# A change to a kernel

A Trainium2 kernel in raw Bass. Each change is traced through the code before it is run; then its result is given, and at the end why.

## The inputs

From the reference program:

~~~python
kernel_name = 'mk_early_fusion_d2_tok_img256_r4_1aaf5f'
~~~

The reference program's inputs, by name, type and shape:

~~~text
x: float32 [4, 1, 1024, 64]
txt: float32 [4, 32, 64]
L0_tok_d_gamma_batched: float32 [1024, 1024]
L0_tok_Wq: float32 [64, 64]
L0_tok_bq: float32 [64]
L0_tok_Wk: float32 [64, 64]
L0_tok_bk: float32 [64]
L0_tok_Wv: float32 [64, 64]
L0_tok_bv: float32 [64]
L0_tok_Wo: float32 [64, 64]
L0_tok_bo: float32 [64]
L0_tok_prelu_a: float32 []
L0_attn_Wq: float32 [64, 256]
L0_attn_Wk: float32 [64, 256]
L0_attn_Wv: float32 [64, 256]
L0_attn_Wo: float32 [256, 64]
L0_attn_bo: float32 [64]
L0_ffn_weight: float32 [1, 8, 64, 64]
L0_ffn_proj_w: float32 [8, 64]
L0_ffn_proj_b: float32 [8]
L0_ffn_scale: float32 [1, 1, 64]
L1_attn_Wq: float32 [64, 64]
L1_attn_Wk: float32 [64, 64]
L1_attn_Wv: float32 [64, 64]
L1_ffn_W_gat: float32 [64, 16]
L1_ffn_att_src: float32 [4, 4]
L1_ffn_att_dst: float32 [4, 4]
L1_ffn_b_gat: float32 [16]
L1_ffn_ln_gamma: float32 [16]
L1_ffn_ln_beta: float32 [16]
L1_ffn_W1: float32 [4, 64, 128]
L1_ffn_b1: float32 [4, 128]
L1_ffn_W2: float32 [4, 128, 64]
L1_ffn_b2: float32 [4, 64]
L1_ffn_edge_index: int32 [2, 262144]
~~~

## The kernel

This version passes the check below. Parts that the changes do not touch are left out, as marked.

~~~python
from contextlib import ExitStack
import numpy as np
import concourse.bass as bass
from concourse import mybir
F32 = mybir.dt.float32
BF16 = mybir.dt.bfloat16
I32 = mybir.dt.int32
ALU = mybir.AluOpType
ACT = mybir.ActivationFunctionType
X = mybir.AxisListType.X
B, T, TXT, D = 4, 1024, 32, 64
S = T + TXT
N = B * S
P = 128
NT = N // P
CH = 352
NCH = S // CH
HEADS, HD = 8, 32
GH = 4
SB = (S + P - 1) // P
# ... lines 21 to 25 left out
EC = N_EDGES // P
FE = 4
HE = FE * FE
CHN = HE + FE
GC = 16
CAP = 160
LO, HI = 64, N // 64
CB = 128
# ... lines 34 to 39 left out
def settle(eng):
    eng.nop(nofuse=True)
class Arena:
    def __init__(self, tensor):
        self.tensor, self.at = tensor, 0
    def take(self, parts, cols, dtype=F32):
        words = cols if dtype != BF16 else (cols + 1) // 2
        words = (words + 7) // 8 * 8
        ap = self.tensor[0:parts, self.at:self.at + words]
        self.at += words
        assert self.at <= self.tensor.shape[1], self.at
        if dtype != F32:
            ap = ap.bitcast(dtype)
        return ap[:, 0:cols]
def build(nc, a, c):
    ctx = ExitStack()
    def sem(name):
        return ctx.enter_context(nc.semaphore(name))
    def sbuf(name, parts, cols, dtype=F32):
        return ctx.enter_context(nc.sbuf_tensor(name, [parts, cols], dtype))
    ident = sbuf("ident", P, P)
# ... lines 61 to 66 left out
    weights = sbuf("weights", P, 2048)
    arena = sbuf("arena", P, 37800)
    ps = ctx.enter_context(nc.psum_tensor("ps", [P, 8, 512], F32))
# ... lines 70 to 74 left out
    m = dict(edge_keys=edge_keys, edge_picked=edge_picked, edge_digits=edge_digits, h=h, xhat=xhat, nc=nc, a=a, c=c, sem=sem, ident=ident, identb=identb, h3=h3, xh3=xh3, xT=xT, dT=dT,
             stats=stats, weights=weights, arena=arena, ps=ps, ctx=ctx)
# ... lines 77 to 82 left out
def gated_attention(m):
    nc, a, sem, ps, dT, ident = m["nc"], m["a"], m["sem"], m["ps"], m["dT"], m["ident"]
    ar = Arena(m["arena"])
    NB = T // P
    TH = 512
    gn = ar.take(P, NB * T)
    gT = ar.take(P, NB * T)
    xn = ar.take(P, NB * D)
    xb = ar.take(D + 1, T)
    q, k = ar.take(D + 1, T), ar.take(D + 1, T)
    v = ar.take(P, NB * D)
    NP = 4
    p = [ar.take(P, TH) for _ in range(NP)]
    ret = [ar.take(D + 1, TH) for _ in range(2)]
    y = ar.take(D, TH)
    yn = ar.take(D, TH)
    txt = ar.take(P, D)
    keys, picked, m8 = ar.take(P, EC), ar.take(P, CAP), ar.take(P, 8)
    src, dst, shi, dhi = (ar.take(P, EC, I32) for _ in range(4))
    digits = ar.take(P, 2 * EC, BF16)
    near, tmp = m["h"][:, 0:EC], m["xhat"][:, 0:EC]
    edges_in, edge_step, sort_step, edges_out = (sem("a_" + s) for s in ("edges_in", "edge_step", "sort_step", "edges_out"))
    RB = CAP // 8 // B
    w = m["weights"]
    wq, wk, wv, wo = (w[0:D + 1, D * i:D * i + D] for i in range(4))
    bo, pa = w[0:D, 4 * D:4 * D + 1], w[0:D, 4 * D + 1:4 * D + 2]
    ident_in, loaded, gamma_in, x_in = sem("a_ident_in"), sem("a_loaded"), sem("a_gamma_in"), sem("a_x_in")
    ones = sem("a_ones")
    g_turned, g_kept, t_turned, t_kept = sem("a_g_turned"), sem("a_g_kept"), sem("a_t_turned"), sem("a_t_kept")
    prep, prep_slots = sem("a_prep"), sem("a_prep_slots")
    scores, gated, summed = sem("a_scores"), sem("a_gated"), sem("a_summed")
    ret_kept, y_made, y_kept, y_step = sem("a_ret_kept"), sem("a_y_made"), sem("a_y_kept"), sem("a_y_step")
    g3 = gn.rearrange("p (k t) -> p k t", k=NB)
    gT3 = gT.rearrange("p (k t) -> p k t", k=NB)
    v3 = v.rearrange("p (k d) -> p k d", k=NB)
    EDGE_STEPS = 16
    with nc.Block() as block:
        @block.sync
        def _(sp):
            sp.dma_start(ident[:], m["c"]["ident"]).then_inc(ident_in, 16)
            sp.dma_start(m["identb"][:], m["c"]["identb"]).then_inc(ident_in, 16)
            e = a["L1_ffn_edge_index"].rearrange("s (p e) -> s p e", p=P)
            sp.dma_start(src, e[0]).then_inc(edges_in, 16)
            sp.dma_start(dst, e[1]).then_inc(edges_in, 16)
            gsrc = a["L0_tok_d_gamma_batched"].rearrange("(k p) s -> p k s", p=P)
            for n in range(4):
                sp.dma_start(g3[:, 2 * n:2 * n + 2, :], gsrc[:, 2 * n:2 * n + 2, :]).then_inc(gamma_in, 16)
            for wt, name, bias in ((wq, "L0_tok_Wq", "L0_tok_bq"), (wk, "L0_tok_Wk", "L0_tok_bk"),
                                    (wv, "L0_tok_Wv", "L0_tok_bv")):
                sp.dma_start(wt[0:D], a[name]).then_inc(loaded, 16)
                sp.dma_start(wt[D:D + 1], a[bias].rearrange("(o d) -> o d", o=1)).then_inc(loaded, 16)
            sp.dma_start(wo[0:D], a["L0_tok_Wo"]).then_inc(loaded, 16)
            sp.dma_start(bo, a["L0_tok_bo"].rearrange("(d o) -> d o", o=1)).then_inc(loaded, 16)
            sp.dma_start(pa, a["L0_tok_prelu_a"].rearrange("(o d) -> o d", o=1).broadcast_to([D, 1])).then_inc(loaded, 16)
            sp.dma_start(txt, a["txt"].rearrange("b t d -> (b t) d")).then_inc(loaded, 16)
            xsrc = a["x"].rearrange("b o (k p) d -> b p (o k) d", p=P)
            with sp.Fori(0, B) as b:
                sp.wait_ge(prep, 8 * b + 1)
                settle(sp)
                sp.dma_start(xn.rearrange("p (k d) -> p k d", k=NB),
                             xsrc[bass.ds(b, 1)].rearrange("b p k d -> p (b k) d")).then_inc(x_in, 16)
            sp.wait_ge(edge_step, EDGE_STEPS)
            sp.wait_ge(sort_step, 3 * RB * B)
            sp.dma_start(m["edge_digits"], digits).then_inc(edges_out, 16)
            sp.dma_start(m["edge_keys"], keys).then_inc(edges_out, 16)
            sp.dma_start(m["edge_picked"], picked).then_inc(edges_out, 16)
            sp.wait_ge(edges_out, 48)
        @block.tensor
# ... lines 151 to 158 stand in the diff
                if n >= 4:
                    pe.wait_ge(g_kept, n - 3)
# ... lines 161 to 166 stand in the diff
            with pe.Fori(0, B) as b:
                pe.wait_ge(x_in, 16 * b + 16)
                for n in range(2):
                    pe.wait_ge(prep_slots, 8 * b + n + 1)
                    settle(pe)
                    for i in range(4):
                        last = pe.transpose(ps[0:D, 6 + n, P * i:P * i + P], xn[:, D * (4 * n + i):D * (4 * n + i) + D], ident[:])
                    last.then_inc(prep, 1)
                pe.wait_ge(prep_slots, 8 * b + 2 + 2)
                for n in range(2, 6):
                    pe.wait_ge(prep_slots, 8 * b + n + 1)
                    wt, th = (wq, wk)[(n - 2) // 2], n % 2
                    pe.matmul(ps[0:D, 6 + n % 2, :], wt, xb[:, TH * th:TH * th + TH], start=True, stop=True).then_inc(prep, 1)
# ... lines 180 to 186 left out
                def score(n):
                    th, j = n // NB, n % NB
                    pe.wait_ge(gated, 16 * b + n + 1)
                    pe.matmul(ps[:, n % 4, :], k[:, P * j:P * j + P], q[:, TH * th:TH * th + TH],
                              start=True, stop=True).then_inc(scores, 1)
                def weigh(n):
                    th, j = n // NB, n % NB
                    pe.wait_ge(gated, 16 * b + n + 1 + 4)
                    if j == 0:
                        pe.wait_ge(y_kept, 2 * b + th + 1)
                    pe.matmul(ps[0:D, 4 + th, :], v3[:, j, :], p[n % NP], start=(j == 0), stop=(j == NB - 1)).then_inc(summed, 1)
                def project(th):
                    pe.wait_ge(ret_kept, 2 * b + th + 1)
                    settle(pe)
                    pe.matmul(ps[0:D, 4 + th, :], wo, ret[th], start=True, stop=True).then_inc(y_made, 1)
                score(0)
                score(1)
                for n in range(2 * NB):
                    if n + 2 < 2 * NB:
                        score(n + 2)
                    weigh(n)
                    if n == NB + 1:
                        project(0)
# ... lines 210 to 223 stand in the diff
                    act.wait_ge(prep, 8 * b + n + 1 + 1)
                    bank = ps[:, 6 + n % 2, :]
                    if n < 2:
                        dst, src = xb[0:D, TH * n:TH * n + TH], bank[0:D]
                    elif n < 6:
                        dst, src = (q, k)[(n - 2) // 2][0:D, TH * (n % 2):TH * (n % 2) + TH], bank[0:D]
                    else:
                        dst, src = v[:, 4 * D * (n - 6):4 * D * (n - 6) + 4 * D], bank[:, 0:4 * D]
                    act.activation(dst, src, ACT.Copy).then_inc(prep_slots, 1)
                for th in range(2):
                    act.wait_ge(summed, 16 * b + NB * (th + 1) + 4)
                    act.activation(ret[th][0:D], ps[0:D, 4 + th, :], ACT.Copy).then_inc(ret_kept, 1)
        @block.vector
        def _(dve):
# ... lines 238 to 267 left out
            with dve.Fori(0, B) as b:
                def finish(th):
                    n = 3 * (2 * b + th)
                    dve.wait_ge(y_made, 2 * b + th + 1)
                    dve.tensor_scalar(y, ps[0:D, 4 + th, :], bo, None, ALU.add).then_inc(y_step, 1)
# ... lines 273 to 275 left out
                    dve.scalar_tensor_tensor(dT[:, bass.ds(b * S + TH * th, TH)], y, 0.0, yn, ALU.max, ALU.add).then_inc(y_step, 1)
                    dve.wait_ge(y_step, n + 3)
                    dve.sem_inc(y_kept, 1)
                def sort(n):
# ... lines 280 to 283 left out
                    if part == 0:
                        if r > 0:
                            dve.wait_ge(sort_step, done)
                            settle(dve)
# ... lines 288 to 291 left out
                    else:
                        dve.wait_ge(sort_step, done)
                        settle(dve)
                        dve.match_replace(out=keys, in_to_replace=m8, in_values=keys, imm_value=NONE).then_inc(sort_step, 1)
                for n in range(2 * NB):
                    th, j = n // NB, n % NB
                    dve.wait_ge(scores, 16 * b + n + 1)
                    dve.wait_ge(summed, 16 * b + n + 1)
                    dve.tensor_tensor(p[n % NP], ps[:, n % 4, :], gT3[:, j, TH * th:TH * th + TH], ALU.mult).then_inc(gated, 1)
                    sort(n)
                    if n == NB + 3:
                        finish(0)
                finish(1)
def norm(m, r, loads):
    nc, sem, ps, dT, ident, h3, xh3, xT = (m[k] for k in ("nc", "sem", "ps", "dT", "ident", "h3", "xh3", "xT"))
# ... lines 307 to 312 left out
    quads = [range(4 * g, min(4 * g + 4, NT)) for g in range((NT + 3) // 4)]
    NG, NQ = len(groups), len(quads)
# ... lines 315 to 318 left out
    with nc.Block() as block:
# ... lines 320 to 323 left out
        def _(pe):
            for g, tiles in enumerate(groups):
                for i, t in enumerate(tiles):
                    last = pe.transpose(ps[:, g, D * i:D * i + D], dT[:, P * t:P * t + P], ident[0:D, 0:D])
                last.then_inc(turned, 1)
            for g, tiles in enumerate(quads):
                pe.wait_ge(step, s0 + STEPS - (2 if tiles[-1] < MID else 0))
                if g >= 3:
                    pe.wait_ge(kept, NQ * r + g - 2)
                for i, t in enumerate(tiles):
                    last = pe.transpose(ps[0:D, 5 + g % 3, P * i:P * i + P], xh3[:, t, :], ident[:])
# ... lines 335 to 370 left out
        def _(act):
# ... lines 372 to 377 left out
            for g, tiles in enumerate(quads):
                lo, n = P * tiles[0], P * len(tiles)
                act.wait_ge(back, NQ * r + g + 1)
                act.activation(xT[0:D, lo:lo + n], ps[0:D, 5 + g % 3, 0:n], ACT.Copy).then_inc(kept, 1)
def softmax_attention(m):
    nc, a, c, sem, ps, dT, xT = (m[k] for k in ("nc", "a", "c", "sem", "ps", "dT", "xT"))
    ar = Arena(m["arena"])
    identb, ident = m["identb"], m["ident"]
# ... lines 386 to 407 left out
    loaded, set_up = sem("b_loaded"), sem("b_set_up")
# ... lines 409 to 424 left out
    def split_unit(eng, u):
        for n in range(2):
            hi, mid, lo = parts[n]
            at = 8 * u + 4 * n
            eng.wait_ge(taken_act, NPJ * u + 3 * n + 3)
            if not (isinstance(u, int) and u == 0):
                eng.wait_ge(parts_out, 96 * u)
            settle(eng)
            eng.tensor_copy(hi, qk[n]).then_inc(split, 1)
            eng.wait_ge(split, at + 1)
            settle(eng)
            eng.tensor_tensor(qk[n], qk[n], hi, ALU.subtract).then_inc(split, 1)
            eng.wait_ge(split, at + 2)
            settle(eng)
            eng.tensor_copy(mid, qk[n]).then_inc(split, 1)
            eng.wait_ge(split, at + 3)
            settle(eng)
            eng.tensor_tensor(lo, qk[n], mid, ALU.subtract).then_inc(split, 1)
# ... lines 443 to 450 left out
    with nc.Block() as block:
        @block.sync
        def _(sp):
            sp.dma_start(mask_kq, c["mask_kq"]).then_inc(loaded, 16)
            sp.dma_start(mask_qk, c["mask_qk"]).then_inc(loaded, 16)
            for g in range(2):
                sp.dma_start(k1[g][96:102], c["bias_k"][:, GH * g:GH * g + GH]).then_inc(loaded, 16)
                sp.dma_start(q1[g][96:100], c["bias_q"][:, GH * g:GH * g + GH]).then_inc(loaded, 16)
# ... lines 459 to 521 left out
        def _(pe):
# ... lines 523 to 537 left out
            def maxima(u, g, n, use):
                if n == NM - 1:
                    pe.wait_ge(maxed, u + 1)
                    settle(pe)
                    pe.transpose(ps[0:GH * SB, bank(use), 0:P], mc, ident[:]).then_inc(projected, 1)
# ... lines 543 to 629 left out
            for n in range(FIRST):
# ... lines 631 to 635 left out
                if n == 2 * NPJ:
                    pe.wait_ge(loaded, 16 * 6)
# ... lines 638 to 647 left out
        def _(act):
# ... lines 649 to 652 left out
            def take(u, n, use, count):
                act.wait_ge(projected, count + 1)
                if n == 0 or n == 3:
                    if not (isinstance(u, int) and u == 0):
                        act.wait_ge(split, 8 * u - 8 + (4 if n == 0 else 8))
                if n == 6 and not (isinstance(u, int) and u == 0):
                    act.wait_ge(second_in, 112 * u)
                if n < 6:
                    dst = qk[n // 3][:, CH * (n % 3):CH * (n % 3) + CH]
                    act.activation(dst, ps[:, bank(use), 0:CH], ACT.Copy, scale=(HD ** -0.5, 1.0)[n // 3]).then_inc(taken_act, 1)
                elif n < 8:
                    act.activation(vs[:, 3 * P * (n - 6):3 * P * (n - 5)], ps[:, bank(use), 0:3 * P], ACT.Copy).then_inc(taken_act, 1)
                else:
                    act.activation(vs[:, 6 * P:8 * P], ps[:, bank(use), 0:2 * P], ACT.Copy)
                    act.activation(vs[0:rows(8), 8 * P:9 * P], ps[0:rows(8), bank(use), 2 * P:3 * P], ACT.Copy).then_inc(taken_act, 1)
# ... lines 668 to 692 left out
        def _(dve):
# ... lines 694 to 702 left out
            def take_max(u, n, use, count):
# ... lines 704 to 720 left out
                at = 3 * (SB * j + i) + k
                dve.reduce_max(mx[0:rows(i), at:at + 1], ps[0:rows(i), bank(use), 0:width], X).then_inc(taken_dve, 1)
            def empty_banks(u, g, ch, b):
# ... lines 724 to 727 left out
                at = 3 * (NCH * u + ch) + 1
# ... lines 729 to 731 left out
                dve.wait_ge(rec_made, at + 2)
                dve.sem_inc(acc_free, 1)
            def norm_chunk(u, g, ch):
                at = 3 * (NCH * u + ch) + 1
                out = oT[g][:, CH * ch:CH * ch + CH]
                dve.reciprocal(rec, rec).then_inc(rec_made, 1)
                dve.wait_ge(rec_made, at + 3)
# ... lines 739 to 762 left out
def binary_experts(m):
    nc, a, c, sem, ps, dT, xT, xh3 = (m[k] for k in ("nc", "a", "c", "sem", "ps", "dT", "xT", "xh3"))
    ar = Arena(m["arena"])
    identb = m["identb"]
    E, IN, OUT = 8, D, D
    NQ, NG = IN * E // P, IN // 4
# ... lines 769 to 783 left out
    loaded, w_in, wstep, w_placed, zeroed = sem("c_loaded"), sem("c_w_in"), sem("c_wstep"), sem("c_w_placed"), sem("c_zeroed")
    logits, gates, signs, made, turned, kept = (sem("c_" + s) for s in ("logits", "gates", "signs", "made", "turned", "kept"))
    sg3 = sg.rearrange("p (k d) -> p k d", d=D)
    g3 = gate.rearrange("p (k e) -> p k e", e=E)
    wl4 = wl.rearrange("p (g f i o) -> p g f i o", g=NG, f=2, i=2)
    def loads(sp):
        sp.dma_start(pw[0:D], a["L0_ffn_proj_w"]).then_inc(loaded, 16)
        sp.dma_start(pw[D:D + 1], a["L0_ffn_proj_b"].rearrange("(o e) -> o e", o=1)).then_inc(loaded, 16)
        sp.dma_start(sc, a["L0_ffn_scale"].rearrange("a b o -> o (a b)")).then_inc(loaded, 16)
        sp.dma_start(pair_sum, c["pair_sum"]).then_inc(loaded, 16)
        src = a["L0_ffn_weight"].rearrange("o e (g i) d -> i e (o g) d", i=4)
        for s in range(3):
            for i in range(4):
                at = 32 * s + E * i
                sp.dma_start(wf[at:at + E].rearrange("p (g d) -> p g d", g=NG), src[i]).then_inc(w_in, 16)
    norm(m, 1, loads)
    with nc.Block() as block:
        @block.sync
        def _(sp):
            sp.wait_ge(wstep, 5)
            sp.wait_ge(zeroed, 1)
            for s in range(3):
                for i in range(4):
                    at = 32 * s + E * i
                    sp.dma_start(wl4[at:at + E, :, i // 2, i % 2, :],
                                 wsplit[s][at:at + E].rearrange("p (g o) -> p g o", g=NG)).then_inc(w_placed, 16)
# ... lines 810 to 825 left out
        def _(pe):
            pe.wait_ge(loaded, 64)
# ... lines 828 to 840 left out
        def _(act):
            act.activation(sg3, xh3, ACT.Sign).then_inc(signs, 1)
            for t in range(NT):
                act.wait_ge(turned, t + 1)
                pb = ps[:, 1 + t % 3, :].bitcast(BF16)
                act.activation(aT[:, :, P * t:P * t + P], pb[:, 0:NQ * P].rearrange("p (q t) -> p q t", q=NQ),
                               ACT.Copy).then_inc(kept, 1)
        @block.vector
        def _(dve):
            dve.wait_ge(loaded, 64)
# ... lines 851 to 873 left out
    def wait_signed(eng, ck, n):
        if on_dve[n]:
            eng.wait_ge(sign_dve, ND * ck + ahead(n)[1] + 1 + ND)
        else:
            eng.wait_ge(sign_act, NA * ck + ahead(n)[0] + 1 + NA)
    def wait_free(eng, ck, n):
        eng.wait_ge(summed, PR * ck + n - NS + 1 + PR)
# ... lines 881 to 954 left out
def retention(m):
    nc, a, c, sem, ps, dT, xT = (m[k] for k in ("nc", "a", "c", "sem", "ps", "dT", "xT"))
    ar = Arena(m["arena"])
# ... lines 958 to 965 left out
    loaded, set_up, xb_in = sem("d_loaded"), sem("d_set_up"), sem("d_xb_in")
# ... lines 967 to 971 left out
    def loads(sp):
        for dst, name in ((wq, "Wq"), (wk, "Wk"), (wv, "Wv")):
            sp.dma_start(dst[0:D], a["L1_attn_" + name]).then_inc(loaded, 16)
        sp.dma_start(decay, c["decay"]).then_inc(loaded, 16)
    norm(m, 2, loads)
    with nc.Block() as block:
# ... lines 978 to 988 left out
        def _(pe):
            pe.wait_ge(loaded, 64)
# ... lines 991 to 1013 left out
            def weigh(b, par, n):
# ... lines 1015 to 1020 left out
                pe.matmul(ps[0:D, 4 + (NCH * par + ch) % 2, o:o + width], v[par][0:r, D * j:D * j + D],
                          p[(NTL * par + n) % NP][0:r, 0:width], start=(j == 0), stop=n in LAST_TILE,
                          skip_group_check=True).then_inc(summed, 1)
# ... lines 1024 to 1040 left out
        def _(act):
            act.sem_inc(prep_kept, 2)
            act.sem_inc(kept, 2)
            def prepare(b, par, n):
                act.wait_ge(prep, NPR * b + n + 1)
                src = ps[:, 6 + n % 2, :]
                if n < 6:
                    ch = n % 3
                    act.activation((q, k)[n // 3][par][0:D, CH * ch:CH * ch + CH], src[0:D, 0:CH], ACT.Copy).then_inc(prep_kept, 1)
                elif n == 6:
                    act.activation(v[par][:, 0:8 * D], src[:, 0:8 * D], ACT.Copy).then_inc(prep_kept, 1)
                else:
                    act.activation(v[par][0:rows(8), 8 * D:9 * D], src[0:rows(8), 0:D], ACT.Copy).then_inc(prep_kept, 1)
            def keep(b, par, ch):
                act.wait_ge(summed, NTL * b + LAST_TILE[ch] + 1 + 4)
                at = b * S + CH * ch
                dst = dT[:, at:at + CH] if isinstance(b, int) else dT[:, bass.ds(at, CH)]
                act.activation(dst, ps[0:D, 4 + (NCH * par + ch) % 2, 0:CH], ACT.Copy).then_inc(kept, 1)
# ... lines 1059 to 1073 left out
        def _(dve):
# ... lines 1075 to 1079 left out
            dve.wait_ge(loaded, 64)
# ... lines 1081 to 1112 left out
class NodeTables:
    def __init__(self, m, nodes, dtab, prod, own, bound, t1, t2, lastrow, G4, G4p, att_s, att_d, wg, loaded, tab):
        self.m, self.nodes, self.dtab, self.prod, self.own, self.bound = m, nodes, dtab, prod, own, bound
        self.t1, self.t2, self.lastrow, self.G4, self.G4p = t1, t2, lastrow, G4, G4p
        self.att_s, self.att_d, self.wg, self.loaded, self.tab = att_s, att_d, wg, loaded, tab
        self.gat, self.step, self.tab_out, self.last_in, self.gmax, self.gall, self.expd = (
            m["sem"]("f_" + s) for s in ("gat", "step", "tab_out", "last_in", "gmax", "gall", "expd"))
# ... lines 1120 to 1131 left out
    def spread(w):
        return w.rearrange("p k (h o) -> p k h o", o=1).broadcast_to([P, NT, FE, FE])
    def write(self, sp):
# ... lines 1135 to 1137 left out
        sp.dma_start(self.lastrow, self.tab[N - 1:N, :].broadcast_to([P, CHN])).then_inc(self.last_in, 16)
    def features(self, pe):
        ps, xT = self.m["ps"], self.m["xT"]
        pe.wait_ge(self.loaded, 112)
# ... lines 1142 to 1153 left out
    def terms(self, dve):
        ps, chain, nodes, split, per_head = self.m["ps"], self.chain, self.nodes, self.split, self.per_head
        chain(dve.memset(self.wg[D:D + 1], 0.0))
        dve.wait_ge(self.loaded, 112)
# ... lines 1158 to 1180 left out
    def own_sums(self, dve, cnt):
        chain, split, spread, own, prod = self.chain, self.split, self.spread, self.own, self.prod
# ... lines 1183 to 1190 left out
def count_clamped(m):
    nc, a, sem, ps = (m[k] for k in ("nc", "a", "sem", "ps"))
    ar = Arena(m["arena"])
    keys, picked, cnt = m["keys"], m["picked"], m["cnt"]
    load, products, gelus, credits = m["chunks"]
# ... lines 1196 to 1203 left out
    NB = EC // CB
# ... lines 1205 to 1212 left out
    with nc.Block() as block:
# ... lines 1214 to 1223 left out
        def _(dve):
# ... lines 1225 to 1228 left out
            with dve.Fori(0, NB // 2) as pair:
                for b in range(2):
                    dve.wait_ge(counted, 2 * pair + b + 1)
# ... lines 1232 to 1244 left out
            dve.wait_ge(counted, NB + 2)
# ... lines 1246 to 1278 left out
def graph_experts(m):
    nc, a, sem, ps, xT, ident, h3 = (m[k] for k in ("nc", "a", "sem", "ps", "xT", "ident", "h3"))
# ... lines 1281 to 1289 left out
    loaded = sem("f_loaded")
# ... lines 1291 to 1295 left out
    def load_vectors(sp):
        sp.dma_start(wg[0:D], a["L1_ffn_W_gat"]).then_inc(loaded, 16)
        for dst, name in ((att_s, "att_src"), (att_d, "att_dst"), (bg, "b_gat"), (gamma, "ln_gamma"), (beta, "ln_beta")):
            sp.dma_start(dst, vec(name, HE)).then_inc(loaded, 16)
        sp.dma_start(b2, vec("b2", FE * D)).then_inc(loaded, 16)
# ... lines 1301 to 1303 left out
    ar = full
    nodes, dtab = k3(ar.take(P, NT * CHN), k=NT), k3(ar.take(P, NT * FE), k=NT)
    prod = k3(ar.take(P, NT * CHN), k=NT)
    own = k3(ar.take(P, NT * CHN), k=NT)
    bound, t1, t2 = (k3(ar.take(P, NT * FE), k=NT) for _ in range(3))
    lastrow, G4, G4p = ar.take(P, CHN), ar.take(P, FE), ar.take(P, FE)
    tab = nc.dram_tensor("node_table", [N, CHN], F32, kind="Internal").ap()
    m["tables"] = NodeTables(m, nodes, dtab, prod, own, bound, t1, t2, lastrow, G4, G4p, att_s, att_d, wg, loaded, tab)
    base = full.at
# ... lines 1313 to 1322 left out
    def combine(eng, chain, tiles):
        for e in range(FE):
            share = ex[:, tiles, e:e + 1].broadcast_to([P, tiles.stop - tiles.start, D])
            chain(eng.tensor_tensor(o4[:, tiles, e, :], o4[:, tiles, e, :], share, ALU.mult))
            chain(eng.tensor_tensor(h3[:, tiles, :], h3[:, tiles, :], o4[:, tiles, e, :], ALU.add))
    with nc.Block() as block:
# ... lines 1329 to 1335 left out
        def _(dve):
# ... lines 1337 to 1342 left out
            def per_row(ap, c):
                return ap.broadcast_to([P, NT, c])
            def vecs(ap):
                return ap.rearrange("p (o c) -> p o c", o=1).broadcast_to([P, NT, ap.shape[1]])
            for b0, lo in ((0, 0), (1, NT // 2 + 1)):
                hi = (NT // 2 + 1, NT)[b0]
                chain(dve.tensor_tensor(own[:, lo:hi, :], own[:, lo:hi, :],
                                        ps[:, b0, 0:(hi - lo) * CHN].rearrange("p (k c) -> p k c", c=CHN), ALU.add))
            chain(dve.reciprocal(t1, own[:, :, HE:]))
            agg = prod[:, :, 0:HE]
            split4 = agg.rearrange("p k (h e) -> p k h e", e=FE)
            chain(dve.tensor_tensor(split4, own[:, :, 0:HE].rearrange("p k (h e) -> p k h e", e=FE),
                                    t1.rearrange("p k (h o) -> p k h o", o=1).broadcast_to([P, NT, FE, FE]), ALU.mult))
# ... lines 1356 to 1405 left out
def gathered_columns(m, ar, tab, dtab, G4, b2):
    nc, sem, ps, identb = (m[k] for k in ("nc", "sem", "ps", "identb"))
# ... lines 1408 to 1414 left out
    rows_ = [k3(ar.take(P, GC * CHN), k=GC) for _ in range(2)]
    hot = k3(ar.take(P, GC * P, BF16), k=GC)
    hot32 = [k3(ar.take(P, GC * P), k=GC) for _ in range(2)]
    hotT = ar.take(P, GC * P, BF16)
    high = [k3(ar.take(P, GC * NT), k=GC) for _ in range(2)]
    dparts = [ar.take(P, NT * FE, BF16) for _ in range(3)]
    drest = ar.take(P, NT * FE)
    looked_up = ar.take(P, 4 * NT * FE).rearrange("p (c k f) -> p c k f", c=4, k=NT)
# ... lines 1423 to 1429 stand in the diff
    flag = ar.take(P, 1)
    flagi = ar.take(P, 1, I32)
    rest = ar.take(P, 1)
    def chained(dve, s, base):
        n = 0
        def chain(instruction):
            nonlocal n
            n += 1
            instruction.then_inc(s, 1)
            dve.wait_ge(s, base + n)
# ... lines 1440 to 1446 stand in the diff
    SELECT_AT = 1
    WEIGH_AT = SELECT_AT + 2 * QG
    STEPS = WEIGH_AT + 7
    def fetch(pool, s, g, par, j, at):
        pool.wait_ge(s["consumed"], g + 1)
        settle(pool)
        pool.tensor_copy(idx[par], srci[:, at]).then_inc(s["idx"], 1)
        pool.wait_ge(s["idx"], g + 1)
        settle(pool)
        for c in range(GC):
            pool.indirect_dma_start(rows_[par][:, c, :], None, tab, bass.IndirectOffsetOnAxis(ap=idx[par][:, c:c + 1], axis=0)).then_inc(s["gathered"][par], 16)
    def onehots(dve, s, g, par, at):
        def col(ap, c):
            return ap.rearrange("p (c o) -> p c o", o=1).broadcast_to([P, GC, c])
        dve.wait_ge(s["turned"], 2 * g + 2)
        dve.wait_ge(s["hot32_made"], g + 1)
        dve.tensor_tensor(hot, col(dlob[:, at], P), iotab.rearrange("p (o v) -> p o v", o=1).broadcast_to([P, GC, P]),
                          ALU.is_equal).then_inc(s["hot"], 1)
        dve.tensor_tensor(high[par], col(dhi[:, at], NT), iota[:, 0:NT].rearrange("p (o v) -> p o v", o=1).broadcast_to([P, GC, NT]),
                          ALU.is_equal).then_inc(s["step"], 1)
        dve.wait_ge(s["step"], STEPS * g + 1)
    def turn(pe, s, g):
        pe.wait_ge(s["hot"], g + 1)
        for i in range(2):
            pe.wait_ge(s["hotT_kept"], 2 * g + i + 1)
            settle(pe)
# ... lines 1473 to 1476 left out
    def keep(act, s, g, par):
        for i in range(2):
            act.wait_ge(s["turned"], 2 * g + i + 1 + 2)
            act.wait_ge(s["looked"], QG * g + 2 * i + 2)
            act.activation(hotT[:, 8 * P * i:8 * P * i + 8 * P], ps[:, 2 + i, :].bitcast(BF16), ACT.Copy).then_inc(s["hotT_kept"], 1)
        act.wait_ge(s["hot"], g + 1)
        act.wait_ge(s["quads"], QG * g + QG)
        act.activation(hot32[par], hot, ACT.Copy).then_inc(s["hot32_made"], 1)
    def look(pe, s, g, q):
        pe.wait_ge(s["hotT_kept"], 2 * g + q // 2 + 1 + 2)
        pe.wait_ge(s["selected"], QG * g + q + 1)
        settle(pe)
        for c in range(NQ):
            for n, part in enumerate(dparts):
                last = pe.matmul(ps[:, 4 + 2 * (q % 2) + c // 2, 256 * (c % 2):256 * (c % 2) + NT * FE],
                                 hotT[:, P * (NQ * q + c):P * (NQ * q + c) + P], part, start=(n == 0), stop=(n == 2))
        last.then_inc(s["looked"], 1)
    def select(dve, s, g, par, q):
        b = 4 + 2 * (q % 2)
        cs = slice(NQ * q, NQ * q + NQ)
        chain = chained(dve, s["step"], STEPS * g + SELECT_AT + 2 * q)
        dve.wait_ge(s["looked"], QG * g + q + 1 + 4)
        src = ps[:, b:b + 2, :].rearrange("p b (c x) -> p (b c) x", c=2)[:, :, 0:NT * FE].rearrange("p c (k f) -> p c k f", f=FE)
        chain(dve.tensor_tensor(looked_up, src, high[par][:, cs, :].rearrange("p c (k o) -> p c k o", o=1).broadcast_to([P, NQ, NT, FE]), ALU.mult))
        dve.sem_inc(s["selected"], 1)
        chain(dve.tensor_reduce(dval[:, cs, :], looked_up.rearrange("p c k f -> p c f k"), X, ALU.add))
    def weigh(dve, s, g, par, j):
        chain = chained(dve, s["step"], STEPS * g + WEIGH_AT)
        dve.wait_ge(s["gathered"][par], 16 * GC * (j + 1))
        g4 = G4.rearrange("p (o v) -> p o v", o=1).broadcast_to([P, GC, FE])
        chain(dve.tensor_tensor(za, rows_[par][:, :, HE:], dval, ALU.add))
        chain(dve.scalar_tensor_tensor(za, za, 0.2, za, ALU.mult, ALU.max))
        chain(dve.tensor_tensor(zb, dval, g4, ALU.add))
        chain(dve.scalar_tensor_tensor(zb, zb, 0.2, zb, ALU.mult, ALU.max))
# ... lines 1511 to 1544 stand in the diff
        act.sem_inc(s["hotT_kept"], 2)
        act.sem_inc(s["turned"], 2)
        act.sem_inc(s["looked"], QG)
    S1 = signals("m")
    step, zeroed = sem("h_step"), sem("h_zeroed")
    GROUPS = CAP // GC
    def at(g):
        return slice(g * GC, g * GC + GC) if isinstance(g, int) else bass.ds(g * GC, GC)
    with nc.Block() as block:
        @block.gpsimd
# ... lines 1555 to 1564 stand in the diff
        def _(pe):
            pe.wait_ge(zeroed, 2)
            pe.matmul(ps[:, 0, 0:330], zero[:, 0:P], zero, start=True, stop=False, skip_group_check=True)
            pe.matmul(ps[:, 1, 0:330], zero[:, 0:P], zero, start=True, stop=False, skip_group_check=True)
            turn(pe, S1, 0)
            for q in range(QG):
                look(pe, S1, 0, q)
            def group(g, par, more):
                add(pe, S1, g, par, 0)
                if more:
                    turn(pe, S1, g + 1)
                add(pe, S1, g, par, 1)
                if more:
                    look(pe, S1, g + 1, 0)
                    look(pe, S1, g + 1, 1)
                add(pe, S1, g, par, 2)
                if more:
                    look(pe, S1, g + 1, 2)
                    look(pe, S1, g + 1, 3)
                add(pe, S1, g, par, 3)
            with pe.Fori(0, GROUPS // 2 - 1) as pair:
                group(2 * pair, 0, True)
                group(2 * pair + 1, 1, True)
            group(GROUPS - 2, 0, True)
            group(GROUPS - 1, 1, False)
        @block.scalar
        def _(act):
            act_credits(act, S1)
            keep(act, S1, 0, 0)
            exps(act, S1, 0)
            with act.Fori(0, GROUPS // 2 - 1) as pair:
                for par in range(2):
                    g = 2 * pair + par + 1
                    keep(act, S1, g, 1 - par)
                    exps(act, S1, g)
            keep(act, S1, GROUPS - 1, 1)
            exps(act, S1, GROUPS - 1)
        @block.vector
        def _(dve):
            dve_credits(dve, S1)
# ... lines 1605 to 1616 left out
            onehots(dve, S1, 0, 0, at(0))
            for q in range(QG):
                select(dve, S1, 0, 0, q)
            weigh(dve, S1, 0, 0, 0)
            def group(g, par, j, more):
                spread(dve, S1, g, par, 0)
                spread(dve, S1, g, par, 1)
# ... lines 1624 to 1630 stand in the diff
                    weigh(dve, S1, g + 1, 1 - par, j + par)
            with dve.Fori(0, GROUPS // 2 - 1) as pair:
                group(2 * pair, 0, pair, True)
                group(2 * pair + 1, 1, pair, True)
            group(GROUPS - 2, 0, GROUPS // 2 - 1, True)
            group(GROUPS - 1, 1, GROUPS // 2 - 1, False)
    S2 = signals("r")
# ... lines 1638 to 1640 left out
    ROUND_STEPS = DEC + 3 * (GC // 8)
    def any_left(eng):
        eng.wait_ge(flagged, 1)
        return eng.If(eng.value_load(flagi[0:1, 0:1], min_val=0, max_val=1) > 0)
    with nc.Block() as block:
# ... lines 1646 to 1656 stand in the diff
                with pe.Fori(0, ROUNDS) as g:
                    turn(pe, S2, g)
                    for q in range(QG):
                        look(pe, S2, g, q)
                    for q in range(QG):
                        add(pe, S2, g, 0, q)
        @block.scalar
        def _(act):
            act_credits(act, S2)
            with any_left(act):
                with act.Fori(0, ROUNDS) as g:
                    keep(act, S2, g, 0)
                    exps(act, S2, g)
        @block.vector
        def _(dve):
            dve_credits(dve, S2)
            dve.wait_ge(all_left, 1)
            dve.tensor_scalar(flagi, flag, NONE / 2, None, ALU.is_gt).then_inc(flagged, 1)
            with any_left(dve):
                with dve.Fori(0, ROUNDS) as g:
                    once = chained(dve, rstep, ROUND_STEPS * g)
                    def chain(instruction):
                        once(instruction)
                        settle(dve)
                    for q in range(GC // 8):
                        chain(dve.max(m8, keys))
                        chain(dve.tensor_copy(picked[:, 8 * q:8 * q + 8], m8))
                        chain(dve.match_replace(out=keys, in_to_replace=m8, in_values=keys, imm_value=NONE))
                    decode(chain, dve, ends, GC, picked[:, 0:GC])
                    dve.sem_inc(S2["decoded"], 1)
                    onehots(dve, S2, g, 0, at(0))
# ... lines 1688 to 1694 stand in the diff
def expert_chunks(m, outE):
    a, sem, ps, xT = (m[k] for k in ("a", "sem", "ps", "xT"))
    wa = Arena(m["weights"])
    w1, w2 = wa.take(D + 1, FE * P), wa.take(P, FE * D)
    hh = [wa.take(P, 3 * P) for _ in range(2)]
# ... lines 1700 to 1705 left out
    def products(pe, i):
        pe.wait_ge(w_in, 48)
        settle(pe)
        def hidden(e):
            if e >= 2:
                pe.wait_ge(gel, FE * i + e - 1)
                settle(pe)
            pe.matmul(ps[:, 2 + e % 2, 0:3 * P], w1[:, P * e:P * e + P], xT[:, bass.ds(i * 3 * P, 3 * P)], start=True, stop=True).then_inc(hid, 1)
        def project(e):
# ... lines 1715 to 1717 left out
            settle(pe)
# ... lines 1719 to 1728 left out
    def gelus(act, i):
# ... lines 1730 to 1735 left out
        act.activation(out3[:, bass.ds(i * 3, 3), :],
                       ps[:, 4:6, :].rearrange("p b (t c) -> p (b t) c", t=2)[:, 0:3, :], ACT.Copy).then_inc(outk, 1)
# ... lines 1738 to 1740 left out
    return load, products, gelus, credits
_TRANSPOSED = ("L1_attn_Wq", "L1_attn_Wk", "L1_attn_Wv", "L0_ffn_proj_w")
def tables():
    bf = mybir.dt.np(BF16)
    i = np.arange(P)
    out = {"ident": np.eye(P, dtype=np.float32), "identb": np.eye(P, dtype=bf)}
# ... lines 1747 to 1758 left out
    pair = np.zeros((P, D), bf)
    pair[i, i % D] = 1
    out["pair_sum"] = pair
# ... lines 1762 to 1784 left out
~~~

## The check

Each version is built for the chip and then run in the instruction-level simulator with its race detector on. The run must end, and the outputs must be finite and agree with the reference within bounds. A version can fail by a data race, a semaphore race, a deadlock, NaN or inf, wrong values, a read of memory that it has not written, or a refusal by the build. The simulator fills memory that was never written with NaN and refuses most reads of bytes that still belong to an earlier tile. The race detector takes semaphore waits and drains, with what follows from them, as order. Queue order serves between TensorE's matmuls and transposes, except in the row-tile case below; on another engine it does not order a compute instruction's write after an earlier compute instruction's read, whatever the distance. It also counts as data races, when nothing orders them, two engines on one PSUM bank and 32-partition quadrant, reads included; two matmuls from different row tiles of one tiling mode into one bank and quadrant; and two Pool instructions in which different Q7 cores both read or both write the same 16 partitions, the cores being counted from each operand's start partition. A wait on an engine's compute instruction covers its earlier compute instructions. Most reads of SBUF or PSUM bytes last written under another tensor's name are refused, padding included.

## Change 1, to the kernel above

~~~diff
--- before.py
+++ after.py
@@ -151,8 +151,6 @@
         def _(pe):
             pe.sem_inc(prep, 1)
             pe.wait_ge(ident_in, 32)
-            pe.wait_ge(loaded, 16 * 10)
-            pe.transpose(ps[0:D, 7, 0:P], txt, ident[:]).then_inc(t_turned, 1)
             for n in range(2 * NB):
                 j, th = n % NB, n // NB
                 pe.wait_ge(gamma_in, 16 * (2 * th + 2))
@@ -161,6 +159,8 @@
                 for i in range(4):
                     last = pe.transpose(ps[:, n % 4, P * i:P * i + P], g3[:, 4 * th + i, P * j:P * j + P], ident[:])
                 last.then_inc(g_turned, 1)
+            pe.wait_ge(loaded, 16 * 10)
+            pe.transpose(ps[0:D, 7, 0:P], txt, ident[:]).then_inc(t_turned, 1)
             pe.wait_ge(g_kept, 2 * NB)
             pe.wait_ge(t_kept, 1)
             pe.wait_ge(ones, 6)
@@ -210,14 +210,14 @@
                 project(1)
         @block.scalar
         def _(act):
+            for n in range(2 * NB):
+                j, th = n % NB, n // NB
+                act.wait_ge(g_turned, n + 1)
+                act.activation(gT3[:, j, TH * th:TH * th + TH], ps[:, n % 4, :], ACT.Copy).then_inc(g_kept, 1)
             act.wait_ge(t_turned, 1)
             for b in range(B):
                 last = act.activation(dT[:, S * b + T:S * b + S], ps[0:D, 7, TXT * b:TXT * b + TXT], ACT.Copy)
             last.then_inc(t_kept, 1)
-            for n in range(2 * NB):
-                j, th = n % NB, n // NB
-                act.wait_ge(g_turned, n + 1)
-                act.activation(gT3[:, j, TH * th:TH * th + TH], ps[:, n % 4, :], ACT.Copy).then_inc(g_kept, 1)
             act.sem_inc(prep_slots, 2)
             with act.Fori(0, B) as b:
                 for n in range(8):
@@ -1423,7 +1423,8 @@
     dval, za, zb, wt = (k3(ar.take(P, GC * FE), k=GC) for _ in range(4))
     val = k3(ar.take(P, GC * CHN), k=GC)
     NQ = 4
-    prod = [ar.take(P, NQ * NT * CHN).rearrange("p (c k f) -> p c k f", c=NQ, k=NT) for _ in range(2)]
+    prod = [ar.take(P, NQ * NT * CHN).rearrange("p (c k f) -> p c k f", c=NQ, k=NT) for _ in range(3)]
+    buffer = (0, 1, 0, 2)
     zero = ar.take(P, 330)
     QG = GC // NQ
     SPLIT = NT // 2 + 1
@@ -1440,7 +1441,7 @@
         return chain
     def signals(tag):
         names = ("decoded", "idx", "consumed", "hot", "step", "turned", "hotT_kept", "hot32_made", "looked",
-                 "selected", "weighable", "weights", "products", "quads")
+                 "selected", "weighable", "weights", "products", "pool_products", "quads")
         s = {n: sem(f"{tag}_{n}") for n in names}
         s["gathered"] = [sem(f"{tag}_gathered_{i}") for i in range(2)]
         return s
@@ -1511,34 +1512,47 @@
         chain(dve.tensor_tensor(za, za, zb, ALU.subtract))
         dve.sem_inc(s["weighable"], 1)
         dve.wait_ge(s["weights"], g + 1)
-        dve.wait_ge(s["products"], QG * g + QG)
+        dve.wait_ge(s["products"], (QG - 1) * g + QG - 1)
+        dve.wait_ge(s["pool_products"], g + 1)
         chain(dve.tensor_copy(val[:, :, HE:], wt))
         chain(dve.tensor_tensor(val[:, :, 0:HE].rearrange("p c (h e) -> p c h e", e=FE),
                                 rows_[par][:, :, 0:HE].rearrange("p c (h e) -> p c h e", e=FE),
                                 wt.rearrange("p c (h o) -> p c h o", o=1).broadcast_to([P, GC, FE, FE]), ALU.mult))
         dve.sem_inc(s["consumed"], 1)
-    def spread(dve, s, g, par, q):
+    def spread(eng, s, g, par, q):
         cs = slice(NQ * q, NQ * q + NQ)
-        dve.wait_ge(s["quads"], QG * g + q - 1 + 2 * QG)
-        dve.tensor_tensor(prod[q % 2], high[par][:, cs, :].rearrange("p c (k o) -> p c k o", o=1).broadcast_to([P, NQ, NT, CHN]),
+        if q < QG - 1:
+            eng.wait_ge(s["quads"], QG * g + (-2, -1, 1)[q] + 2 * QG)
+            signal = s["products"]
+        else:
+            eng.wait_ge(s["consumed"], g + 1 + 2)
+            settle(eng)
+            eng.wait_ge(s["quads"], QG * g + 2 * QG)
+            settle(eng)
+            signal = s["pool_products"]
+        eng.tensor_tensor(prod[buffer[q]], high[par][:, cs, :].rearrange("p c (k o) -> p c k o", o=1).broadcast_to([P, NQ, NT, CHN]),
                           val[:, cs, :].rearrange("p c (o f) -> p c o f", o=1).broadcast_to([P, NQ, NT, CHN]),
-                          ALU.mult).then_inc(s["products"], 1)
+                          ALU.mult).then_inc(signal, 1)
     def exps(act, s, g):
         act.wait_ge(s["weighable"], g + 1)
         act.activation(wt, za, ACT.Exp).then_inc(s["weights"], 1)
     def add(pe, s, g, par, q):
         if q == 0:
             pe.wait_ge(s["hot32_made"], g + 1 + 1)
-        pe.wait_ge(s["products"], QG * g + q + 1 + QG)
+        if q < QG - 1:
+            pe.wait_ge(s["products"], (QG - 1) * (g + 1) + q + 1)
+        else:
+            pe.wait_ge(s["pool_products"], g + 1 + 1)
         settle(pe)
         for c in range(NQ):
             lhs = hot32[par][:, NQ * q + c, :]
-            pe.matmul(ps[:, 0, 0:SPLIT * CHN], lhs, prod[q % 2][:, c, 0:SPLIT, :], start=False, stop=False, skip_group_check=True)
-            last = pe.matmul(ps[:, 1, 0:(NT - SPLIT) * CHN], lhs, prod[q % 2][:, c, SPLIT:, :], start=False, stop=False, skip_group_check=True)
+            pe.matmul(ps[:, 0, 0:SPLIT * CHN], lhs, prod[buffer[q]][:, c, 0:SPLIT, :], start=False, stop=False, skip_group_check=True)
+            last = pe.matmul(ps[:, 1, 0:(NT - SPLIT) * CHN], lhs, prod[buffer[q]][:, c, SPLIT:, :], start=False, stop=False, skip_group_check=True)
         last.then_inc(s["quads"], 1)
     def dve_credits(dve, s):
         dve.sem_inc(s["quads"], 2 * QG)
-        dve.sem_inc(s["products"], QG)
+        dve.sem_inc(s["products"], QG - 1)
+        dve.sem_inc(s["pool_products"], 1)
         dve.sem_inc(s["selected"], 2)
     def act_credits(act, s):
         act.sem_inc(s["hot32_made"], 1)
@@ -1555,10 +1569,15 @@
         def _(pool):
             pool.iota(iotai, [[1, P]], base=0, channel_multiplier=0).then_inc(zeroed, 1)
             pool.sem_inc(S1["consumed"], 2)
-            with pool.Fori(0, GROUPS // 2) as pair:
+            for g in range(2):
+                fetch(pool, S1, g, g, 0, at(g))
+            with pool.Fori(0, GROUPS // 2 - 1) as pair:
                 for par in range(2):
                     g = 2 * pair + par
-                    fetch(pool, S1, g, par, pair, at(g))
+                    spread(pool, S1, g, par, QG - 1)
+                    fetch(pool, S1, g + 2, par, pair + 1, at(g + 2))
+            for g in range(GROUPS - 2, GROUPS):
+                spread(pool, S1, g, g % 2, QG - 1)
             flat = m["outE"].rearrange("p (k c) -> p k c", k=NT)
             pool.tensor_tensor(flat, flat, b2.rearrange("p (o c) -> p o c", o=1).broadcast_to([P, NT, FE * D]), ALU.add)
         @block.tensor
@@ -1624,7 +1643,6 @@
                 if more:
                     onehots(dve, S1, g + 1, 1 - par, at(g + 1))
                 spread(dve, S1, g, par, 2)
-                spread(dve, S1, g, par, 3)
                 if more:
                     for q in range(QG):
                         select(dve, S1, g + 1, 1 - par, q)
@@ -1646,11 +1664,12 @@
         @block.gpsimd
         def _(pool):
             pool.partition_all_reduce(flag, rest, P, bass.bass_isa.ReduceOp.max).then_inc(all_left, 1)
-            pool.sem_inc(S2["consumed"], 1)
+            pool.sem_inc(S2["consumed"], 2)
             with any_left(pool):
                 with pool.Fori(0, ROUNDS) as g:
                     pool.wait_ge(S2["decoded"], g + 1)
                     fetch(pool, S2, g, 0, g, at(0))
+                    spread(pool, S2, g, 0, QG - 1)
         @block.tensor
         def _(pe):
             with any_left(pe):
@@ -1688,7 +1707,7 @@
                     for q in range(QG):
                         select(dve, S2, g, 0, q)
                     weigh(dve, S2, g, 0, g)
-                    for q in range(QG):
+                    for q in range(QG - 1):
                         spread(dve, S2, g, 0, q)
                     dve.wait_ge(S2["quads"], QG * g + QG + 2 * QG)
                     settle(dve)
~~~

### Trace

1. Diff, in order.
 - PE in `gated_attention`: the `loaded` wait and the `txt` transpose into bank 7 move after the gamma loop.
 - ACT: the `dT` text copies move after the gamma copies.
 - `prod`: two buffers become three, with `buffer = (0, 1, 0, 2)`.
 - `signals`: a new `pool_products`.
 - `weigh`: waits on `products` at 3g+3 and on `pool_products` at g+1.
 - `spread`: takes an engine; q=3 uses `consumed`, `quads` and `pool_products`.
 - `add`: new waits and new buffer indices. Credits become 3 and 1.
 - Pool, main block: fetches 0 and 1, then spread(g) and fetch(g+2), then the last two spreads.
 - DVE: spread 3 removed.
 - Repair block: `consumed` credit 2, a Pool spread, DVE spreads 0 to 2.

2. First two hunks. `loaded` gets 3*2+3+1 = 10 DMAs, so 160 is reachable. The PE gamma loop waits `g_kept >= n - 3`, and ACT now serves the gamma copies first, so trip n=4 needs copy 0 only. After trip 15 PE raises `t_turned`, and ACT's text copies follow copy 15. Bank 7 is next written by the prep transposes, which follow `pe.wait_ge(t_kept, 1)`. Gamma uses banks 0 to 3, so there is no bank conflict. No cycle arises, and the `loaded` wait still precedes the first weight matmul.

3. Space. Each `prod` is 4*33*20 = 2640 words, so growth is 10560 bytes per partition in the arena. The printed takes of `gathered_columns` come to about 17600 words with three buffers, and the `NodeTables` takes to about 2600, against 37800. `outE`, at 33*256 = 8448 words, may be in there too. Some takes are left out, so the total cannot be formed; the printed part leaves thousands of words.

4. The Pool operand. `high` is [128,4,33] broadcast to [128,4,33,20], `val` is broadcast in the middle dim, and the output is contiguous: partitions plus three free dims, fp32, all in SBUF. All start at partition 0, so each Q7 core keeps its own 16 partitions. PSUM is not touched, which the Trainium skill's GPSIMD page forbids to this engine.

5. Does Pool see finished `val` and `high`? Pool waits `consumed >= g + 1 + 2`. The credit is 2, so g=0 needs 3, which is DVE's first increment. DVE issues it after the `chain` waits on both `val` writes; `onehots` has waited on `STEPS * g + 1`. For g=9 the value is 12 = 2+10. Reads follow writes.

6. Overwriting `val` and `high`. weigh(g+1) waits `pool_products >= g+2`: credit 1 plus Pool spreads 0..g. It also waits `products >= 3(g+1)+3`, credit 3 plus three per group through g. So `val` is free. onehots(g+2), which rewrites the same `high[par]`, comes after weigh(g+1) on DVE and inherits that order.

7. Buffer reuse, `prod[2]`. Only q=3 uses it. Pool waits `quads >= 4g + 8`; the credit is 8, so 4g adds are complete, through add(g-1,3). At g=0 the credit meets it, and the earlier `consumed` wait already orders that credit. Sound.

8. Buffer reuse, `prod[1]` and `prod[0]`. For q=1 the previous reader is add(g-1,1), needing 4g-2 adds; the wait gives 4g-1. For q=2 the reader is add(g,0), needing 4g+1; the wait gives exactly that. For q=0 the reader is add(g-1,2), needing 4g-1, yet the offset -2 gives only 4g-2. At g=1 that is two adds where three are needed. Does anything else order spread(g,0) after add(g-1,2)?

9. The PE `group(g-1)` order is add 0, turn, add 1, look 0, look 1, add 2, look 2, look 3, add 3. DVE runs select(g,0..3) before weigh(g), and spread(g,0) follows. select(g,3) waits `looked >= 4g + 4 + 4`; with credit 4 that is look(g,3), issued after add(g-1,2). The TensorE page of the Trainium skill says matmuls complete in program order, and a wait on an engine's compute instruction covers its earlier compute instructions. So the reads of `prod[0]` are complete: for g=1, look(1,3) stands behind add(0,2). The short `quads` count is covered. In the repair block the PE runs the looks of each round before its adds, so look(g,3) again stands behind add(g-1,2); the line `dve.wait_ge(S2["quads"], QG * g + QG + 2 * QG)` also waits for all four adds of round g before round g+1.

10. `add` counts. q<3 waits 3(g+1)+q+1: credit 3, plus 3g, plus q+1. q=3 waits g+2: credit 1 plus g+1 Pool spreads. Both are exact. `pool_products` is raised by DVE's credit and by Pool, but Pool's first increment follows `consumed` 3, which follows the credit in DVE order, so no value can be met in two ways.

11. Pool loop. GROUPS is 10. Fetches 0 and 1 need `consumed` 1 and 2, the credit. The loop runs 4 trips: spreads 0..7 and fetches 2..9; then spreads 8 and 9. fetch(g+2) waits `consumed >= g+3`, so weigh(g) has read `rows_[par]` and waited for all its gathers before `idx[par]` changes. `gathered[par]` therefore holds one group in flight, and the counts 256*(j+1) match.

12. Cycle check. spread(g) on Pool needs weigh(g) and add(g-1,3). weigh(g) needs gather g (fetched earlier in the queue) and spread(g-1). add(g-1,3) needs spread(g-1) and, before it on PE, look(g,3), which needs `selected` 4g+4, i.e. select(g,1) beyond the credit of 2. select(g,3) needs look(g,3), which stands ahead of add(g-1,3), so DVE does not need the Pool spread there. Every edge points backwards. Last group: add(9,3) needs spread(9), which needs weigh(9) and add(8,3). It ends.

13. Repair block. Credit 2 makes fetch(1) wait only for 2, met by the credit. Could it overwrite `rows_[0]` early? spread(0) stands in front on Pool and waits 3, which is weigh(0); later rounds shift alike. `high[0]` and `val` are rewritten only after DVE's all-adds wait, and add 3 followed Pool's product. One fetch, one spread and four adds per round balance.

14. Weighing. No fault was reached. The riskiest access is DVE's write of `prod[0]` in spread(g,0), whose own `quads` wait is one short; `dve.wait_ge(s["looked"], QG * g + q + 1 + 4)` in select(g,3) closes it, with the PE order behind it. The residual risk is in arena takes and lines left out. The forecast is a pass.

Verdict before the run: it passes the check (chance of passing: 85 in 100).

### Result

The version failed with a semaphore race.

~~~text
SemaphoreRace: PE (I-99) waits for semaphore $106 a_gamma_in >= 32, which can be met by SP (I-56) (incremented it to 16), SP (I-57) (incremented it to 32) and also by SP (I-58) (incremented it to 48), SP (I-59) (incremented it to 64): on hardware the wait may pass after either.
~~~

## Trying a fix

PE waits for `a_gamma_in` >= 32, but SP issues four gamma DMAs (I-56 to I-59) on that semaphore with no wait between them. Their increments total 64. At th = 0, `16 * (2 * th + 2)` counts the first two, while I-58 and I-59 are ordered neither after the wait nor after I-56 and I-57. Partial increments of all four can fill the 32 while columns that the transposes read are missing. The order that hid this likely came from `pe.wait_ge(loaded, 16 * 10)`, since those ten DMAs are issued after gamma on the same queue; the change moves that wait behind the loop. A repair can count all four increments before the first transpose. Waiting for the full 64 does so without restoring the `loaded` wait in front. `ident_in` at 32 and `loaded` at 160 are already exact totals.

~~~diff
--- before.py
+++ after.py
@@ -154,5 +154,5 @@
             for n in range(2 * NB):
                 j, th = n % NB, n // NB
-                pe.wait_ge(gamma_in, 16 * (2 * th + 2))
+                pe.wait_ge(gamma_in, 16 * 4)
                 if n >= 4:
                     pe.wait_ge(g_kept, n - 3)
~~~

Four gamma DMAs supply exactly 64, so no uncounted increment remains and every column of `g3` has landed before any transpose. SP issues all four without waiting for PE, so no cycle arises, and the text transpose stays behind the gamma loop. No space is added. The remaining risk is a second fault in the Pool spreads, hidden by this early stop; their printed counts balance, but left-out arena takes and setup lines leave some doubt. Chance of passing: 84 in 100.

The patched version passed the check.

The pass confirms that waiting for the full 64 ends the semaphore race and that nothing later in the change fails this check; the patched version was not run on a chip. The patch cures the fault but orders more than needed: trips with th=0 transpose blocks 0 to 3, which the first two DMAs fill, yet now wait for all four. That gives up their overlap with the last two loads. One semaphore per half would keep it.

## Why change 1 failed

The deciding rule stands in the message and in the Trainium skill's DMA page: DMAs in flight that share a semaphore can fill each other's count, so a wait below the total can pass with data stale. Among such DMAs, an uncounted increment is safe only when it is ordered after the wait or after the increments that the wait counted.

Before the change, the `loaded` wait at 160 stood first. Its ten DMAs are issued after gamma on the same queue, and the check let that wait cover all four gamma increments. With that wait behind the loop, a chip too could pass the wait for 32 on partial increments of all four DMAs.

The trace in hindsight. Step 2 went wrong. It checked the moved `loaded` wait only against its own consumers: "the `loaded` wait still precedes the first weight matmul". What now ran without it was the gamma loop, whose wait on `gamma_in` no step counted. The `.then_inc(gamma_in, 16)` line, the wait and SP's order with gamma before `loaded` were all printed.

Step 10 applied just this test to `pool_products` but not to the DMA semaphore. Its counts, and those of steps 7 to 9 and 11 to 13, hold on recount. Step 8's short `quads` count is still in the patched version, which passed, covered as step 9 says. Step 14 named that as the riskiest access, which ranked the wrong place.

To carry over. When a wait moves below other waits on the same engine, check each wait it used to precede: one below the final count of a semaphore shared by several in-flight DMAs may have passed the check only because the check lets the moved wait cover those DMAs; on the chip DMA completion is not first-in, first-out per issuing engine.
